# A change to a kernel

A Trainium2 kernel in raw Bass. Each change is traced through the code before it is run; then its result is given, and at the end why.

## The inputs

From the reference program:

~~~python
kernel_name = 'mk_flamingo_gated_d2_seqx_r4_b9f3e1'
~~~

The reference program's inputs, by name, type and shape:

~~~text
x: float32 [32, 112, 256]
ctx_512: float32 [32, 375, 128]
g_xattn: float32 [2]
g_ffn: float32 [2]
L0_xattn_Wq: float32 [256, 256]
L0_xattn_bq: float32 [256]
L0_xattn_Wk: float32 [128, 256]
L0_xattn_bk: float32 [256]
L0_xattn_Wv: float32 [128, 256]
L0_xattn_bv: float32 [256]
L0_xattn_Wo: float32 [256, 256]
L0_xattn_bo: float32 [256]
L0_ffn_wf: float32 [256, 256]
L0_ffn_uf: float32 [256, 256]
L0_ffn_bf: float32 [256]
L0_ffn_wi: float32 [256, 256]
L0_ffn_ui: float32 [256, 256]
L0_ffn_bi: float32 [256]
L0_ffn_wc: float32 [256, 256]
L0_ffn_uc: float32 [256, 256]
L0_ffn_bc: float32 [256]
L0_ffn_wo: float32 [256, 256]
L0_ffn_uo: float32 [256, 256]
L0_ffn_bo: float32 [256]
L0_ffn_in_c: float32 [256]
L1_xattn_Wq: float32 [256, 1024]
L1_xattn_Wk: float32 [128, 1024]
L1_xattn_Wv: float32 [128, 1024]
L1_xattn_Wo: float32 [1024, 256]
L1_xattn_bo: float32 [256]
L1_ffn_centroids: float32 [64, 256]
L1_ffn_expert_biases: float32 [64]
L1_ffn_Ws_up: float32 [256, 128]
L1_ffn_Ws_down: float32 [128, 256]
L1_ffn_W_up: float32 [64, 256, 128]
L1_ffn_W_down: float32 [64, 128, 256]
~~~

## The kernel

This version passes the check below. Parts that the changes do not touch are left out, as marked.

~~~python
import math
from contextlib import ExitStack
import concourse.bass as bass
from concourse import mybir
from concourse.alu_op_type import AluOpType as ALU
F32 = mybir.dt.float32
U32 = mybir.dt.uint32
I32 = mybir.dt.int32
ACT = mybir.ActivationFunctionType
AX = mybir.AxisListType.X
P = 128
LN_EPS = 1e-5
# ... lines 13 to 15 left out
BANKS = 8
# ... lines 17 to 59 left out
class Lanes:
    def __init__(self, order, n_seq):
        self.order, self.n_seq = order, n_seq
        self.lane = {name: lane for _, _, name, lane in order}
        self.n = {(lane, k): sum(x[1] == k and x[3] == lane for x in order)
                  for lane in set(self.lane.values()) for k in ("pre", "post", "own")}
    def before(self, i, name):
# ... lines 67 to 79 left out
        for _, kind, x, of in self.order:
# ... lines 81 to 84 left out
    def out(self, j, name):
        if isinstance(j, int) and j < 0:
            return 0
        kind = next(k for _, k, x, _ in self.order if x == name)
        return self.before(j + {"pre": -1, "post": 1, "own": 0}[kind], name) + 1
    def run(self, hooks, i, h, par, first=False, last=False):
        for slot, kind, name, _ in self.order:
# ... lines 92 to 113 left out
def experts_shape(t):
    NB, NQ, _ = t["x"].shape
# ... lines 116 to 119 left out
def allocate(nc, es, t):
    def sb(name, shape):
        return es.enter_context(nc.sbuf_tensor(name, shape, F32))
# ... lines 123 to 127 left out
    w = dict(
        ident=sb("ident", [P, P]),
# ... lines 130 to 139 left out
        earlier=sb("earlier", [P, P]),
# ... lines 141 to 145 left out
def allocate_a(nc, es, t):
    def sb(name, shape):
        return es.enter_context(nc.sbuf_tensor(name, shape, F32))
# ... lines 149 to 179 left out
    sp.dma_start(to.ctxn[par][:, :full, :], rows[:full * P].rearrange("(c p) d -> p c d", p=P)).then_inc(to.ctx_in[par], 16)
    sp.dma_start(to.ctxn[par][:NK - full * P, full, :], rows[full * P:]).then_inc(to.ctx_in[par], 16)
def setup(nc, t, w, bank, first):
    NB, NQ, D = t["x"].shape
    H, CC = 16, D // P
    DK0 = D // H
    E = t["L1_ffn_W_up"].shape[0]
    with ExitStack() as es:
        def sb(name, shape):
            return es.enter_context(nc.sbuf_tensor(name, shape, F32))
        def sem(name):
            return es.enter_context(nc.semaphore(name))
        cen, bo_raw, g_raw = sb("cen", [E, D]), sb("bo_raw", [P, 2, D]), sb("g_raw", [P, 4])
        CAP, _ = experts_shape(t)
        region_i = es.enter_context(nc.sbuf_tensor("region_i", [P, E], I32))
        more = sem("more_consts")
        in_c, nat = sb("in_c", [P, CC]), sb("nat", [P, len(GATE_WEIGHTS), CC, D])
        rows_i = es.enter_context(nc.sbuf_tensor("rows_i", [P, 3], I32))
        halved = sem("rows_halved")
        loaded, consts = sem("loaded"), sem("consts")
        g_ready, scaled = sem("g_ready"), sem("scaled")
        nat_in = [sem(f"nat_in{n}") for n in range(len(GATE_WEIGHTS))]
        written, evacuated, state = sem("set_written"), sem("set_evacuated"), sem("state_zeroed")
        chunked = "(c p) n -> p c n"
        column = "(c p) -> p c"
        loads = [
            (g_raw[:, 0:2], bcast(t["g_xattn"], 2)), (g_raw[:, 2:4], bcast(t["g_ffn"], 2)),
            (w["wq0"][:], t["L0_xattn_Wq"].rearrange(chunked, p=P)),
            (w["wo0"][:], t["L0_xattn_Wo"].rearrange(chunked, p=P)),
            (w["wk0"][:], t["L0_xattn_Wk"]), (w["wv0"][:], t["L0_xattn_Wv"]),
            (w["bv0"][:, 0:D], bcast(t["L0_xattn_bv"], D)), (w["bv0"][:, D:2 * D], bcast(t["L0_xattn_bv"], D)),
            (bo_raw[:, 0, :], bcast(t["L0_xattn_bo"], D)), (bo_raw[:, 1, :], bcast(t["L1_xattn_bo"], D)),
            (w["bo_ffn"][:], bcast(t["L0_ffn_bo"], D)), (w["ebias"][:], bcast(t["L1_ffn_expert_biases"], E)),
            (cen[:], t["L1_ffn_centroids"]),
        ]
        columns = [
            (w["bq0"], "L0_xattn_bq"), (w["bk0"], "L0_xattn_bk"), (w["gate_bias"][:, 0, :], "L0_ffn_bf"),
            (w["gate_bias"][:, 1, :], "L0_ffn_bi"), (w["gate_bias"][:, 2, :], "L0_ffn_bc"), (in_c, "L0_ffn_in_c"),
        ]
        n_loads = len(loads) + len(columns)
        EARLY = 6
        with nc.Block() as block:
            @block.sync
            def _(sp):
                for dst, src in loads:
                    sp.dma_start(dst, src).then_inc(loaded, 16)
                for j in range(2):
                    load_sequence(sp, t, first, j, j)
                for dst, name in columns:
                    sp.dma_start(dst[:], t[name].rearrange(column, p=P), allow_slow_non_contiguous=True).then_inc(loaded, 16)
            @block.gpsimd
            def _(pool):
                ident = w["ident"]
                nc.gpsimd.memset(ident[:], 0.0).then_inc(consts, 1)
                nc.gpsimd.memset(w["neg_half"][:], -0.5).then_inc(consts, 1)
                nc.gpsimd.memset(w["ones"][:], 1.0).then_inc(more, 1)
                nc.gpsimd.memset(w["earlier"][:], 1.0).then_inc(more, 1)
                nc.gpsimd.memset(w["chosen"][:], 0.0).then_inc(more, 1)
                nc.gpsimd.iota(region_i[:], pattern=[[CAP // 8, 64]], base=0, channel_multiplier=0).then_inc(more, 1)
                pool.wait_ge(consts, 2)
                nc.gpsimd.affine_select(out=ident[:], in_=ident[:], compare_op=ALU.not_equal, fill=1.0, base=0,
                                        pattern=[[-1, P]], channel_multiplier=1).then_inc(consts, 1)
                nc.gpsimd.iota(rows_i[:, 0:1], pattern=[[0, 1]], base=0, channel_multiplier=1).then_inc(halved, 1)
                pool.wait_ge(more, 4)
                nc.gpsimd.affine_select(out=w["earlier"][:], in_=w["earlier"][:], compare_op=ALU.is_gt, fill=0.0, base=0,
                                        pattern=[[1, P]], channel_multiplier=-1).then_inc(more, 1)
            @block.scalar
            def _(act):
                for n, name in enumerate(GATE_WEIGHTS):
                    act.dma_start(nat[:, n], t[f"L0_ffn_{name}"].rearrange(chunked, p=P)).then_inc(nat_in[n], 16)
                act.wait_ge(loaded, 16 * n_loads)
                nc.scalar.activation(w["g_tanh"][:], g_raw[:], ACT.Tanh).then_inc(g_ready, 1)
            @block.tensor
            def _(pe):
                used = [0]
                def start():
                    n = used[0]
                    used[0] += 1
                    if n >= BANKS:
                        pe.wait_ge(evacuated, n - BANKS + 1)
# ... lines 260 to 267 stand in the diff
                            mm = pe.transpose(b[:, ic * D + mc * P:ic * D + mc * P + P],
                                              nat[:, n, mc, ic * P:(ic + 1) * P], ident[:])
# ... lines 270 to 282 stand in the diff
                used = [0]
                def evacuate(dst, n):
                    b = bank[used[0] % BANKS]
                    used[0] += 1
                    dve.wait_ge(written, used[0])
                    nc.vector.tensor_copy(dst, b[:, 0:n]).then_inc(evacuated, 1)
                for name in GATE_WEIGHTS[:EARLY]:
                    evacuate(flat(w[name + "T"][:]), CC * D)
                evacuate(flat(w["cenT"][:]), CC * E)
                dve.wait_ge(g_ready, 1)
                for n in range(2):
                    nc.vector.tensor_scalar(w["tgbo"][n][:], bo_raw[:, n, :], w["g_tanh"][:, n:n + 1], None, ALU.mult).then_inc(scaled, 1)
                nc.vector.tensor_scalar(w["gate_bias"][:, 0:2, :], w["gate_bias"][:, 0:2, :], 0.5, None, ALU.mult).then_inc(scaled, 1)
                dve.wait_ge(halved, 1)
                nc.vector.tensor_scalar(rows_i[:, 1:2], rows_i[:, 0:1], 4, None, ALU.arith_shift_right).then_inc(halved, 1)
                dve.wait_ge(halved, 2)
                nc.vector.tensor_scalar(rows_i[:, 2:3], rows_i[:, 1:2], 1, None, ALU.bitwise_and).then_inc(halved, 1)
                dve.wait_ge(halved, 3)
                nc.vector.tensor_scalar(w["half"][:, 1:2], rows_i[:, 2:3], float(DK0) ** -0.5, None, ALU.mult).then_inc(halved, 1)
                dve.wait_ge(halved, 4)
                nc.vector.tensor_scalar(w["half"][:, 0:1], w["half"][:, 1:2], -1.0, float(DK0) ** -0.5, ALU.mult, ALU.add).then_inc(halved, 1)
                dve.wait_ge(halved, 5)
                for e in range(2):
                    nc.vector.tensor_scalar(w["bq0h"][:, e, :], w["bq0"][:], w["half"][:, e:e + 1], None, ALU.mult).then_inc(scaled, 1)
                dve.wait_ge(state, 1)
                for c in range(CC):
                    nc.vector.tensor_scalar(w["cT"][:, c, :], w["cT"][:, c, :], in_c[:, c:c + 1], None, ALU.add).then_inc(scaled, 1)
                dve.wait_ge(more, 5)
                nc.vector.tensor_scalar(w["region"][:], region_i[:], 8.0, 1.0, ALU.mult, ALU.add).then_inc(scaled, 1)
                for name in GATE_WEIGHTS[EARLY:]:
                    evacuate(flat(w[name + "T"][:]), CC * D)
                dve.wait_ge(scaled, 6 + CC)
def layer0_phase(nc, t, w, bank, arriving, x1pre_d, ctxT_d, rows_d):
    x, ctx = t["x"], t["ctx_512"]
    NB, NQ, D = x.shape
    NK = ctx.shape[1]
    H, CC = 16, D // P
    DK = D // H
    KEYS = key_chunks(NK)
    KC = len(KEYS)
    NT = H // 4
    NV = 2
    assert D == 2 * P and ctx.shape[2] == P and DK == 16
    uses = Lanes(ORDER_A, NB)
    s_bank, pt_bank = bank[0:4], bank[4:6]
    lane_bank = {"dve": bank[6], "act": bank[7]}
    ident, g_tanh = w["ident"], w["g_tanh"]
    LEAD = 4
    RING = 8
    PT_RING = 16
    DVE_KEEPS = (3, )
    def head(n):
        return 8 * (n // 8) + 2 * (n % 4) + n // 4 % 2
    def loads(j, par):
        return (j - par) * 8 + 16
    def kept_by_dve(n):
        return n % 4 in DVE_KEEPS
    def kept(i, n):
        if n < 0:
            i, n = i - 1, H + n
        mine = sum(kept_by_dve(m) for m in range(n))
        each = len(DVE_KEEPS) * NT
        return each * i + mine, (H - each) * i + n - mine
    def place(name):
        return [x for _, _, x, _ in uses.order].index(name)
    def later(*names):
        return max(names, key=place)
    for one, other in (("ctxT", "k0"), ("ctxT", "k1"), ("ctxT", "v01"), ("ctxT", "v2"), ("xT", "q"), ("va1", "wo"), ("wo", "lnT"),
                       ("lnT", "gate_f"), ("lnT", "gate_i"), ("lnT", "gate_g"), ("lnT", "h_in")):
        assert place(one) < place(other)
    last_post = later("gate_f", "gate_i", "gate_g", "h_in")
    with ExitStack() as es:
        def sb(name, shape):
            return es.enter_context(nc.sbuf_tensor(f"{name}_0", shape, F32))
        def sem(name):
            return es.enter_context(nc.semaphore(f"{name}_0"))
        kT = [sb(f"kT{n}", [P, CC, NK]) for n in range(2)]
        qT = [sb(f"qT{n}", [P, CC, 2, NQ]) for n in range(2)]
        ctxn, xt, x_in, ctx_in = arriving.ctxn, arriving.xt, arriving.x_in, arriving.ctx_in
        ctxT = sb("ctxT", [P, NK])
# ... lines 363 to 368 left out
        CAP, _ = experts_shape(t)
# ... lines 370 to 392 left out
        with nc.Block() as block:
            @block.sync
            def _(sp):
# ... lines 396 to 435 left out
            def _(pe):
# ... lines 437 to 446 left out
                def turn(i, n):
                    wait_kept(pe, i, n - 1)
                    pe.wait_ge(exped, H * i + n + 1)
                    for c in range(KC):
                        mm = pe.transpose(pt_bank[n % 2][:, c * NQ:(c + 1) * NQ],
                                          prob[:, n % RING, c * P:(c + 1) * P], ident[:NQ, :NQ])
# ... lines 453 to 458 left out
                def values(v):
                    def f(i, par, n):
# ... lines 461 to 463 left out
                        for g in (2 * v, 2 * v + 1):
                            for c, (_, size) in enumerate(KEYS):
# ... lines 466 to 472 left out
                def transposed(name, src, ready):
                    def f(j, par, n):
                        misc = lane(name, n)
                        pe.wait_ge(ready, j + 1)
                        for c in range(CC):
                            mm = pe.transpose(misc[:, c * NQ:(c + 1) * NQ], src[:, c * P:(c + 1) * P], ident[:NQ, :NQ])
# ... lines 479 to 488 left out
                def ctx_transposed(j, par, n):
                    misc = lane("ctxT", n)
                    pe.wait_ge(ctx_in[par], 2 * loads(j, par))
                    for c, (k, size) in enumerate(KEYS):
                        mm = pe.transpose(misc[:, k:k + size], ctxn[par][:size, c, :], ident[:size, :size])
# ... lines 494 to 509 left out
                def inverse(v):
                    def f(p, par, n):
                        misc = lane(f"r{v}", n)
                        pe.wait_ge(expanded, NV * p + v + 1)
                        left(pe.transpose(misc[:, :NQ], rexp[:, v, :], ident[:NQ, :NQ]), f"r{v}")
# ... lines 515 to 577 left out
            def _(act):
# ... lines 579 to 651 left out
            def _(dve):
# ... lines 653 to 782 left out
                for _, kind, name, _ in uses.order:
# ... lines 784 to 793 left out
            def _(pool):
# ... lines 795 to 816 left out
def layer1_phase(nc, t, w, bank, x1pre_d, ctxT_d, rows_d, x3_d, wdn, wup, table, beyond, in_wq):
# ... lines 818 to 830 left out
    s_bank, pt_bank = bank[0:4], bank[4:6]
    lane_bank = {"dve": bank[6], "act": bank[7]}
    ident, g_tanh = w["ident"], w["g_tanh"]
# ... lines 834 to 842 left out
    def place(name):
        return [x for _, _, x, _ in uses.order].index(name)
# ... lines 845 to 853 left out
    with ExitStack() as es:
        def sb(name, shape):
            return es.enter_context(nc.sbuf_tensor(f"{name}_1", shape, F32))
        def sem(name):
            return es.enter_context(nc.semaphore(f"{name}_1"))
# ... lines 859 to 891 left out
        CAP, N = experts_shape(t)
# ... lines 893 to 895 left out
        upto, picked, ahead, more = (in_wq([P, E]) for _ in range(4))
# ... lines 897 to 926 left out
        with nc.Block(no_gpsimd_drain=True) as block:
            @block.sync
            def _(sp):
# ... lines 930 to 970 left out
            def _(pe):
# ... lines 972 to 979 left out
                def turn(i, n):
                    wait_kept(pe, i, n - 1)
                    pe.wait_ge(exped, H * i + n + 1)
                    for c in range(KC):
                        mm = pe.transpose(pt_bank[n % 2][:, c * NQ:(c + 1) * NQ],
                                          prob[:, n % RING, c * P:(c + 1) * P], ident[:NQ, :NQ])
# ... lines 986 to 994 left out
                def values(g):
                    def f(i, par, n):
# ... lines 997 to 999 left out
                        for a in range(2):
                            for c, (_, size) in enumerate(KEYS):
                                for b in range(2):
                                    m = 4 * g + 2 * a + b
                                    mm = pe.matmul(out[DK * b:DK * b + DK, a * NQ:(a + 1) * NQ], vals[:size, c, DK * m:DK * m + DK],
                                                   pT[:size, m % PT_RING, c * NQ:(c + 1) * NQ], start=(c == 0), stop=(c == KC - 1))
                        left(mm, f"va{g}")
                    return f
                def transposed(name, src, ready):
                    def f(j, par, n):
                        misc = lane(name, n)
                        pe.wait_ge(ready, j + 1)
                        for c in range(CC):
                            mm = pe.transpose(misc[:, c * NQ:(c + 1) * NQ], src[:, c * P:(c + 1) * P], ident[:NQ, :NQ])
                        left(mm, name)
                    return f
                def q(g):
                    def f(j, par, n):
                        misc = lane(f"q{g}", n)
                        other_lane(f"q{g}", j, "xT")
                        for a in range(4):
                            p = 4 * g + a
                            for c in range(CC):
                                mm = pe.matmul(misc[:, a * NQ:(a + 1) * NQ], w["wq1"][:, c, p * P:(p + 1) * P], xT[:, c, :],
                                               start=(c == 0), stop=(c == CC - 1))
                        left(mm, f"q{g}")
                    return f
                def k(p):
                    def f(j, par, n):
                        misc = lane(f"k{p}", n)
                        pe.wait_ge(ctx_in[par], loads(j, par))
                        mm = pe.matmul(misc[:, :NK], w["wk1"][:, p * P:(p + 1) * P], ctxT[par][:], start=True, stop=True)
                        left(mm, f"k{p}")
                    return f
                def v(half, c):
                    def f(j, par, n):
                        misc = lane(f"v{half}{c}", n)
                        pe.wait_ge(ctx_in[par], loads(j, par))
                        k, size = KEYS[c]
                        mm = pe.matmul(misc[:size, :HALF], ctxT[par][:, k:k + size],
                                       w["wv1"][:, half * HALF:(half + 1) * HALF], start=True, stop=True)
                        left(mm, f"v{half}{c}")
                    return f
                def inverse(g):
                    def f(p, par, n):
                        misc = lane(f"r{g}", n)
                        pe.wait_ge(expanded, NT * p + g + 1)
                        for a in range(2):
                            mm = pe.transpose(misc[:, a * NQ:(a + 1) * NQ], rexp[:, g % 2, a * P:(a + 1) * P], ident[:NQ, :NQ])
                        left(mm, f"r{g}")
                    return f
                def wo(p, par, n):
                    misc = lane("wo", n)
                    for c in range(PAIRS):
                        mm = pe.matmul(misc[:NQ, :D], oT[par][:, c, :], w["wo1"][:, c, :], start=(c == 0), stop=(c == PAIRS - 1))
                    left(mm, "wo")
                def router(p, par, n):
                    misc = lane("router", n)
                    for c in range(CC):
                        mm = pe.matmul(misc[:NQ, :E], x1T[:, c, :], w["cenT"][:, c, :], start=(c == 0), stop=(c == CC - 1))
                    left(mm, "router")
                def rank(p, par, n):
                    misc = lane("rank", n)
                    pe.wait_ge(routed, N_ROUTER * p + 5)
                    wait(pe, placed, N_PLACED * p)
                    pe.matmul(misc[:NQ, :E], w["earlier"][:NQ, :NQ], rt[:, 4, :], start=True, stop=False)
                    mm = pe.matmul(misc[:NQ, :E], w["ones"][:NQ, :NQ], w["chosen"][:], start=False, stop=True)
                    left(mm, "rank")
                def shared_up(p, par, n):
                    misc = lane("shared_up", n)
                    other_lane("shared_up", p, "lnT")
                    for c in range(CC):
                        mm = pe.matmul(misc[:, :NQ], w["sup"][:, c, :], x1T[:, c, :], start=(c == 0), stop=(c == CC - 1))
                    left(mm, "shared_up")
                def shared_down(p, par, n):
                    misc = lane("shared_down", n)
                    pe.wait_ge(shared, 3 * (p + 1))
                    mm = pe.matmul(misc[:NQ, :D], hs[:], w["sdn"][:], start=True, stop=True)
                    left(mm, "shared_down")
                hooks = {"xT": transposed("xT", xln, x_normed), "wo": wo, "lnT": transposed("lnT", x1ln, y_normed),
                         "router": router, "rank": rank, "shared_up": shared_up, "shared_down": shared_down}
# ... lines 1081 to 1086 stand in the diff
                def next_scores(i, par, g, last):
                    if g + 1 < NT:
                        scores(i, par, g + 1)
                    elif not last:
                        scores(i + 1, 1 - par, 0)
                def body(i, par, first, last):
                    for g in range(NT):
                        n = 4 * g
                        uses.run(hooks, i, n, par, first, last)
                        next_scores(i, par, g, last)
                        uses.run(hooks, i, n + 1, par, first, last)
                        turn(i, n)
                        turn(i, n + 1)
                        uses.run(hooks, i, n + 2, par, first, last)
                        turn(i, n + 2)
                        turn(i, n + 3)
                        uses.run(hooks, i, n + 3, par, first, last)
                for i in range(NB):
                    body(i, i % 2, i == 0, i == NB - 1)
                def count():
                    pe.wait_ge(exped, H * NB)
                    pe.matmul(bank[0][:, :E], w["ones"][:NQ, :], w["chosen"][:], start=True, stop=False)
                    pe.matmul(bank[0][:, :E], w["ones"][:NQ, :], rt[:, 4, :], start=False, stop=True).then_inc(counted, 1)
                rank_alone = hooks["rank"]
                def rank_and_count(p, par, n):
                    rank_alone(p, par, n)
                    count()
                shared_down_alone = hooks["shared_down"]
                def table_and_shared_down(p, par, n):
                    pe.wait_ge(made, N_TABLE)
                    for column, of in enumerate((0, 2)):
                        for c in range(CH):
                            mm = pe.transpose(bank[2 + column][0:1, c * P:(c + 1) * P], found[:, of, c:c + 1], ident[:])
                        mm.then_inc(table_turned, 1)
                    shared_down_alone(p, par, n)
                hooks["rank"] = rank_and_count
                hooks["shared_down"] = table_and_shared_down
                uses.run(hooks, NB, None, 0, last=True)
                for c in range(CH):
                    pe.wait_ge(made, N_MADE - CH + c + 1)
                    mm = pe.matmul(bank[1][:, c * P:(c + 1) * P], w["ones"][:], overlaps[:, c * P:(c + 1) * P], start=True, stop=True)
                mm.then_inc(spread, 1)
                pe.wait_ge(table_kept, 2)
                pe.wait_ge(weighted, NB)
                for _ in range(36):
                    pe.transpose(bank[0][:, :P], ident[:], ident[:])
            def full(eng, lane, n):
                eng.wait_ge(lane_full[lane], n + 1)
                return lane_bank[lane]
            def valued(eng, i, g):
                wait(eng, lane_full["dve"], uses.out(i, f"va{g}"))
            def room_in_pT(eng, i, n):
                g = n // 4 - PT_RING // 4
                valued(eng, i if g >= 0 else i - 1, g % NT)
            def room_in_vals(eng, j, half):
                valued(eng, j - 1, 2 * half + 1)
            @block.scalar
            def _(act):
                def exponentials(i, par, n):
                    r = n % 4
                    act.wait_ge(maxed, H * i + n + 1)
                    if n == 0:
                        wait(act, inverted, NT * (i - 1))
                    wait(act, turned, H * i + n + 1 - RING)
                    nc.scalar.activation(prob[:, n % RING, :NK], s_bank[r][:NQ, :NK], ACT.Exp, bias=nmax[:, r:r + 1],
                                         accum_out=rsum[:, par, n:n + 1]).then_inc(exped, 1)
                def keep_turned(i, n):
                    act.wait_ge(turned, H * i + n + 1)
                    room_in_pT(act, i, n)
                    nc.scalar.copy(pT[:, n % PT_RING, :], pt_bank[n % 2][:, :KC * NQ]).then_inc(kept_act, 1)
                def q(g):
                    def f(j, par, n):
                        misc = full(act, "act", n)
                        wait(act, scored, H * (j - 1))
                        nc.scalar.activation(flat(qT[par][:, 4 * g:4 * g + 4, :]), misc[:, :4 * NQ], ACT.Copy,
                                             scale=float(DK) ** -0.5).then_inc(lane_free["act"], 1)
                    return f
                def k(p):
                    def f(j, par, n):
                        misc = full(act, "act", n)
# ... lines 1167 to 1236 left out
            def _(dve):
# ... lines 1238 to 1397 left out
                for _, part in parts_x:
# ... lines 1399 to 1439 left out
                def tile_counts():
# ... lines 1441 to 1444 left out
                    step(nc.vector.tensor_scalar(tiles_i[:, 0, :], bank[0][:, :E], float(P - 1), None, ALU.add))
                    step(nc.vector.tensor_scalar(final[:, :E], bank[0][:, :E], -float(P), 0.0, ALU.add, ALU.max))
# ... lines 1447 to 1462 left out
                def keep_table():
                    to = table.rearrange("o (n k) -> o n k", k=2)
                    for column in range(2):
                        dve.wait_ge(table_turned, column + 1)
                        nc.vector.tensor_copy(to[:, :, column], bank[2 + column][0:1, :CH * P]).then_inc(table_kept, 1)
                def overlapped():
                    step(nc.vector.tensor_tensor(found[:, 3, :], found[:, 3, :], found[:, 2, :], ALU.subtract))
                    for c in range(CH):
                        step(nc.vector.tensor_scalar(overlaps[:, c * P:(c + 1) * P], ident[:], found[:, 3, c:c + 1], None, ALU.mult))
                    assert done[0] == N_MADE
                    dve.wait_ge(spread, 1)
                    nc.vector.tensor_scalar(beyond, bank[1][:, :CH * P], tau[:, 0:1], float(NOWHERE), ALU.is_gt, ALU.mult)
# ... lines 1475 to 1495 left out
            def _(pool):
# ... lines 1497 to 1570 left out
def expert_phase(nc, t, w, bank, rows_d, results_d, x3_d, out, table, beyond, hid, wup, wdn):
    NB, NQ, D = t["x"].shape
    E = t["L1_ffn_W_up"].shape[0]
    CAP, N = experts_shape(t)
# ... lines 1575 to 1579 left out
    with ExitStack() as es:
        def sem(name):
            return es.enter_context(nc.semaphore(name))
        def sb(name, shape):
            return es.enter_context(nc.sbuf_tensor(name, shape, F32))
# ... lines 1585 to 1592 left out
        ident = w["ident"]
# ... lines 1594 to 1599 left out
        got = [of([P, 2, RUN + GAP]) for of in (in_wup, in_wdn) for _ in range(EACH)]
# ... lines 1601 to 1626 left out
        with nc.Block() as block:
            @block.sync
            def _(sp):
# ... lines 1630 to 1647 left out
            def _(pool):
# ... lines 1649 to 1656 left out
            def _(pe):
                def turn_rows(n, b):
                    pe.wait_ge(x_in[b], passes(n, b, RB) + 16)
                    for c in range(CC):
                        mm = pe.transpose(bank[b % 2][:, c * P:(c + 1) * P], xr[:, b, c * P:(c + 1) * P], ident[:])
                    mm.then_inc(x_turned, 1)
                def up(n, b, e):
                    pe.wait_ge(xT_out, n + 1)
                    for c in range(CC):
                        mm = pe.matmul(bank[2 + b % 2][:, :P], xrT[:, b % 2, c * P:(c + 1) * P],
# ... lines 1667 to 1669 left out
                def turn_hidden(n, b):
                    pe.wait_ge(silued, n + 1)
                    pe.transpose(bank[4 + b % 2][:, :P], hid[:, b % 2, :], ident[:]).then_inc(h_turned, 1)
                def down(n, b, e):
                    pe.wait_ge(hT_out, n + 1)
                    pe.matmul(bank[6 + b % 2][:, :D], hidT[:, b % 2, :], wdn[:, bass.ds(e, 1), :].rearrange("p o d -> p (o d)"),
# ... lines 1676 to 1695 left out
                for _ in range(20):
                    pe.transpose(bank[6][:, :P], ident[:], ident[:])
# ... lines 1698 to 1708 left out
            def _(dve):
                def keep_xT(n, b):
                    dve.wait_ge(x_turned, n + 1)
                    nc.vector.tensor_copy(xrT[:, b % 2, :], bank[b % 2][:, :D]).then_inc(xT_out, 1)
                def keep_hT(n, b):
                    dve.wait_ge(h_turned, n + 1)
                    nc.vector.tensor_tensor(dest[:, b:b + 1], xr[:, b % RB, D:D + 1], beyond[:, bass.ds(n, 1)], ALU.add)
                    nc.vector.tensor_copy(hidT[:, b % 2, :], bank[4 + b % 2][:, :P]).then_inc(hT_out, 1)
# ... lines 1717 to 1736 left out
            def _(act):
                def silu(n, b):
                    act.wait_ge(upped, n + 1)
                    nc.scalar.activation(hid[:, b % 2, :], bank[2 + b % 2][:, :P], ACT.Silu).then_inc(silued, 1)
                def keep_result(n, b):
                    wait(act, res_out[b % RES], passes(n, b, RES))
                    act.wait_ge(downed, n + 1)
                    nc.scalar.activation(res[:, b % RES, :], bank[6 + b % 2][:, :D], ACT.Copy, scale=xr[:, b % RB, D + 1:D + 2]).then_inc(res_made, 1)
# ... lines 1745 to 1764 left out
def build_kernel(nc, t, out):
    NB, NQ, D = t["x"].shape
    E = t["L1_ffn_W_up"].shape[0]
    CAP, N = experts_shape(t)
# ... lines 1769 to 1774 left out
    with ExitStack() as es:
        def sb(name, shape, dt=F32):
            return es.enter_context(nc.sbuf_tensor(name, shape, dt))
        bank = [es.enter_context(nc.psum_tensor(f"bank{n}", [P, 512], F32)) for n in range(BANKS)]
        w = allocate(nc, es, t)
        with ExitStack() as layer0:
            w |= allocate_a(nc, layer0, t)
            arriving = Arriving(nc, layer0, t)
            setup(nc, t, w, bank, arriving)
            layer0_phase(nc, t, w, bank, arriving, x1pre_d, ctxT_d, rows_d)
        with ExitStack() as weights:
# ... lines 1786 to 1790 left out
            layer1_phase(nc, t, w, bank, x1pre_d, ctxT_d, rows_d, x3_d, wdn, wup, table, beyond, in_wq)
            expert_phase(nc, t, w, bank, rows_d, results_d, x3_d, out, table, beyond, hid, wup, wdn)
# ... lines 1793 to 1812 left out
~~~

## The check

Each version is built for the chip and then run in the instruction-level simulator with its race detector on. The run must end, and the outputs must be finite and agree with the reference within bounds. A version can fail by a data race, a semaphore race, a deadlock, NaN or inf, wrong values, a read of memory that it has not written, or a refusal by the build. The simulator fills memory that was never written with NaN and refuses most reads of bytes that still belong to an earlier tile. The race detector takes semaphore waits and drains, with what follows from them, as order. Queue order serves between TensorE's matmuls and transposes, except in the row-tile case below; on another engine it does not order a compute instruction's write after an earlier compute instruction's read, whatever the distance. It also counts as data races, when nothing orders them, two engines on one PSUM bank and 32-partition quadrant, reads included; two matmuls from different row tiles of one tiling mode into one bank and quadrant; and two Pool instructions in which different Q7 cores both read or both write the same 16 partitions, the cores being counted from each operand's start partition. A wait on an engine's compute instruction covers its earlier compute instructions. Most reads of SBUF or PSUM bytes last written under another tensor's name are refused, padding included.

## Change 1, to the kernel above

~~~diff
--- before.py
+++ after.py
@@ -260,8 +260,12 @@
                     return bank[n % BANKS]
                 ident = w["ident"]
                 pe.wait_ge(consts, 3)
+                def turn_nothing(b, times):
+                    for _ in range(times):
+                        pe.transpose(b[:, :P], ident[:], ident[:])
                 def turn_gate(n):
                     b = start()
+                    turn_nothing(b, 24 if n == 0 else 8)
                     pe.wait_ge(nat_in[n], 16)
                     for ic in range(CC):
                         for mc in range(CC):
@@ -270,13 +274,15 @@
                     mm.then_inc(written, 1)
                 for n in range(EARLY):
                     turn_gate(n)
+                b = start()
+                turn_nothing(b, 8)
                 pe.wait_ge(loaded, 16 * n_loads)
-                b = start()
                 for ic in range(CC):
                     mm = pe.transpose(b[:, ic * E:(ic + 1) * E], cen[:, ic * P:(ic + 1) * P], ident[:E, :E])
                 mm.then_inc(written, 1)
                 for n in range(EARLY, len(GATE_WEIGHTS)):
                     turn_gate(n)
+                turn_nothing(b, 24)
             @block.vector
             def _(dve):
                 nc.vector.memset(w["cT"][:], 0.0).then_inc(state, 1)
@@ -1081,6 +1087,8 @@
                 hooks |= {f"q{g}": q(g) for g in range(2)} | {f"k{p}": k(p) for p in range(PAIRS)}
                 hooks |= {f"v{half}{c}": v(half, c) for half in range(2) for c in range(KC)} | {f"r{g}": inverse(g) for g in range(NT)}
                 hooks |= {f"va{g}": values(g) for g in range(NT)}
+                for _ in range(36):
+                    pe.transpose(bank[0][:, :P], ident[:], ident[:])
                 uses.run(hooks, -1, None, 1, first=True)
                 pe.wait_ge(prob_padded, 1)
                 scores(0, 0, 0)
~~~

### Trace

1. The hunks in order.
 - Hunk 1a adds `turn_nothing(b, times)`, which issues `pe.transpose(b[:, :P], ident[:], ident[:])`: columns 0..127 of a PSUM bank, all 128 partitions, no semaphore.
 - Hunk 1b puts 24 of these (n == 0) or 8 (other n) into `turn_gate`, after `start()` and before `pe.wait_ge(nat_in[n], 16)`.
 - Hunk 2a moves the centroid set's `b = start()` above the wait on `loaded` and adds 8 idle transposes.
 - Hunk 2b adds `turn_nothing(b, 24)` after the last gate loop.
 - Hunk 3 adds 36 idle transposes into `bank[0]` at the head of layer 1's PE program.

2. Operands. `ident` is fp32 [P, P] in SBUF and the output is 128 fp32 columns of a 512-column bank, so one bank holds it. `ident` is made on Pool by a memset and the `affine_select` that brings `consts` to 3. `pe.wait_ge(consts, 3)` stands above every idle transpose of setup. The operand is written before it is read.

3. Gate sets, idle part first. At n = 0, `start()` gives bank 0 with no wait, since 0 < 8. The 24 idle transposes write bank 0 columns 0..127, then the four real transposes write columns 0..511 (`ic * D + mc * P`, D = 256). Could an idle result survive or clash? The Trainium skill's PSUM page says TensorE writes land in issue order and that a transpose overwrites or, for fp32, is subject to the flags; the real ones are separate transposes over the same columns. DVE reads bank 0 only after `dve.wait_ge(written, 1)`, and the increment sits on the last real `mm`. That closes the first trip. n = 3 uses bank 3 and n = 5 uses bank 5 in the same way.

4. Centroid set. Six calls of `start()` came before, so `b = start()` takes index 6 and returns `bank[6]`, again without a wait. Moving it above `loaded` changes no index. Eight idle transposes write columns 0..127, then two real ones write `b[:, ic * E:(ic + 1) * E]`, and the last increments `written` to 7. DVE's seventh `evacuate` waits for `written >= 7` and copies `b[:, 0:CC * E]` into `cenT`, then increments `evacuated` to 7. Up to here the bank is safe.

5. Late gates and the tail. The loop `for n in range(EARLY, len(GATE_WEIGHTS))` calls `turn_gate(n)`. Which bank does `turn_nothing(b, 24)` hit afterwards? Inside `turn_gate`, `b = start()` is a local name. The outer `b` is still the one from the centroid set: bank 6. So 24 transposes write columns 0..127 of bank 6, the columns where the centroid transposes begin.

6. What orders those writes after DVE's copy out of bank 6? PE waits on `evacuated` only in `start()`: `pe.wait_ge(evacuated, n - BANKS + 1)` for n >= 8. With the first late gate at index 7 there is no wait. Index 8 waits for 1, index 9 for 2. The copy of bank 6 is evacuation 7, so only index 14 would wait for it. The last index equals `len(GATE_WEIGHTS)`, whose definition is left out; 14 gate matrices would be needed. The printed names suggest a much smaller family: `gate_f`, `gate_i`, `gate_g`, `h_in` in layer 0 and three gate biases. The late gates' other waits, `nat_in[n]`, come from ACT's DMAs, which wait for nothing on DVE. Nothing printed covers the copy.

7. Consequence. PE after its last gate may write bank 6 while DVE is still evacuating earlier sets or reading bank 6. That is a write after read across engines on one bank and all four quadrants, unordered. If the idle writes land before the copy, `cenT` also receives identity columns, but the ordering fault is there on every schedule. `turn_nothing` in the last position has no semaphore at all.

8. Layer 1. The 36 transposes use `bank[0]`, which is `s_bank[0]`. Its first reader in this block consumes scores, and `scores(0, 0, 0)` is issued later on the same PE queue. Earlier users belong to the preceding `nc.Block()`, finished before this one. `ident` comes from `allocate`, outside the layer 0 stack, so its bytes keep their name. This place closes.

9. Weighing. Idle transposes in the gates, centroid set and layer 1 all lie before a real write on the same queue. The tail after the late gates does not: it reuses the outer `b`, bank 6, against DVE's evacuation 7 with no sufficient wait. The forecast is a reported data race between the PE write and the DVE read of bank 6 in setup, with wrong `cenT` values only as a later possibility. The unseen length of `GATE_WEIGHTS` is the sole reservation.

Verdict before the run: it fails with a data race (chance of passing: 6 in 100).

### Result

The version failed with a data race.

~~~text
PsumBankConflict: PSUM bank conflict (core 0): PE WRITE(bank6) and the earlier DVE READ(bank6) both use PSUM bank 6, partitions 0-31, and nothing orders them: the earlier instruction is DVE instruction #8 and engine PE is only synchronized with DVE instructions through #2.
Prior Instruction I-279 : DVE TensorCopy wait:S[set_written]>=7 out=[dt.float32@cenT_set:[[128, 128], [1, 128]]] in=[dt.float32@bank6_set:[[512, 128], [1, 128]]]  update:S[set_evacuated]++1
Current Instruction I-239 :  PE Matmult out=[dt.float32@bank6_set:[[512, 128], [1, 128]]] in=[dt.float32@ident_set:[[128, 128], [1, 128]], dt.float32@ident_set:[[128, 128], [1, 128]]] start_tensor_calc=True stop_tensor_calc=True is_transpose=True tile_size=(128, 128) tile_position=(0, 0) 
~~~

## Trying a fix

Steps 5 to 7 found it: the tail's I-239 writes bank6, still named by the outer `b`, against I-279, the copy that waits for `set_written` 7. PE is covered through DVE #2, the copy at #8. A fresh `b = start()` supplies bank and wait together.

~~~diff
--- before.py
+++ after.py
@@ -283,4 +283,5 @@
                 for n in range(EARLY, len(GATE_WEIGHTS)):
                     turn_gate(n)
+                b = start()
                 turn_nothing(b, 24)
             @block.vector
~~~

The message's #2 and #8 point to nine real sets, so the tail likely takes index 9: `bank[1]`, after `evacuated` reaches 2, the copy of that bank. DVE reads it no more in setup. The second copy needs only `written` 2, already issued, so no deadlock arises, and `written` keeps its count. The remaining risk is layer 1's 36 transposes into `bank[0]`, which rest on the block boundary, as the kernel's other bank reuse from one block to the next does. Chance of passing: 91 in 100.

The patched version passed the check.

The run confirms that the check accepts the tail on a bank from `start()`, with the added idle transposes still in place; the patched version was not run on a chip. The patch cures the fault. It gives up starting the tail before evacuation 2. Keeping bank 6 behind a wait for `evacuated >= 7` would order it too, but later. The 36 transposes of layer 1 were not tested alone.

## Why change 1 failed

The rule is the stated check, and the Trainium skill's PSUM page agrees: TensorE and VectorE on one bank and quadrant must be kept apart. The first kernel had no such tail: each of its set writes took its bank from `start()`, which waits before a bank is reused.

A chip would be exposed too. By the skill page, overlap raises `PSUM_COLLISION` and spoils reads.

The trace in hindsight. The forecast before the first run was right. Steps 5 and 6 decided it, and both hold.

Step 6 guessed that `GATE_WEIGHTS`, whose definition is left out, is much shorter than 14. The message settles this: synchronization through the first evacuation gives a last index of 8, so eight matrices, and closes the reservation in step 9. Step 8 rested on an unprinted block end and on the unprinted `scores`. The patched version keeps those 36 transposes and the idle ones before the sets, so the check accepts them.

To carry over. When filler matmuls are added to a ring of PSUM banks, check which bank each name denotes at that point and whether the producer has waited for that bank's last evacuation. A filler after the last real set needs a bank whose last reader is already ordered before it, by a wait made earlier or by one of its own.
